# A change to a kernel

A Trainium2 kernel in Tile. Each change is traced through the code before it is run; then its result is given, and at the end why.

## The inputs

The reference program's inputs, by name, type and shape:

~~~text
x: float32 [16, 128, 256]
ctx_512: float32 [16, 128, 128]
itok_BxS2xS_0_7: int32 [16, 128, 128]
L0_attn_Wq: float32 [256, 256]
L0_attn_bq: float32 [256]
L0_attn_Wk: float32 [256, 256]
L0_attn_bk: float32 [256]
L0_attn_Wv: float32 [256, 256]
L0_attn_bv: float32 [256]
L0_attn_Wo: float32 [256, 256]
L0_attn_bo: float32 [256]
L0_xattn_proj_in: float32 [8, 512, 256]
L0_xattn_proj_out: float32 [8, 256, 512]
L0_ffn_weight: float32 [256, 256]
~~~

## The kernel

This version passes the check below.

~~~python
from contextlib import ExitStack
import concourse.bass as bass
import concourse.tile as tile
from concourse import mybir
from concourse.bass import ts
from concourse.masks import make_identity
from concourse._compat import with_exitstack
F32 = mybir.dt.float32
BF16 = mybir.dt.bfloat16
I32 = mybir.dt.int32
AF = mybir.ActivationFunctionType
ALU = mybir.AluOpType
AX = mybir.AxisListType
P = 128
MASKED = -1e30
TAKEN = -3e38
MAGIC = 12582912.0
def view(ap, offset, dims):
    return bass.AP(ap.tensor, ap.offset + offset, [ap.ap[0], *dims])
@with_exitstack
def decoder_kernel(ctx: ExitStack, tc: tile.TileContext, i: dict, out: bass.AP):
    nc = tc.nc
    NB, S, D = 16, 128, 256
    NH, DH, TOPK = 16, 16, 32
    E, DFF = 8, 512
    SIZES = (1, 1, 2, 2, 2, 2, 2, 2, 2)
    FIRST = [sum(SIZES[:t]) for t in range(len(SIZES))]
    NT = len(SIZES)
    TB = max(SIZES)
    T = TB * S
    DC = D // P
    FC = DFF // P
    HC = NH // DC
    NQ = S // 16
    SCALE = 1.0 / (DH ** 0.5)
    const = ctx.enter_context(tc.tile_pool(name="const", bufs=1))
    wts = ctx.enter_context(tc.tile_pool(name="wts", bufs=1))
    b1 = ctx.enter_context(tc.tile_pool(name="b1", bufs=1))
    b2 = ctx.enter_context(tc.tile_pool(name="b2", bufs=2))
    b3 = ctx.enter_context(tc.tile_pool(name="b3", bufs=3))
    PS = bass.MemoryType.PSUM
    ps = ctx.enter_context(tc.tile_pool(name="ps", bufs=4, space=PS))
    psh = ctx.enter_context(tc.tile_pool(name="psh", bufs=2, space=PS))
    pso = ctx.enter_context(tc.tile_pool(name="pso", bufs=2, space=PS))
    def psum(name, dtype=F32):
        return ps.tile([P, 512], dtype, tag="ps", name=name)
    def load(t, q):
        n, toks = SIZES[t], slice(FIRST[t] * S, (FIRST[t] + SIZES[t]) * S)
        xT = b2.tile([P, DC, T], F32, tag="xT", name=f"xT{t}")
        q.dma_start(xT[:, :, : n * S], i["xT"][:, toks].rearrange("(c p) s -> p c s", p=P))
        x = b3.tile([P, TB, D], F32, tag="x", name=f"x{t}")
        nc.sync.dma_start(x[:, :n], i["x"][toks, :].rearrange("(b p) d -> p b d", p=P))
        return xT, x
    def load_gates(t):
        n, bs = SIZES[t], slice(FIRST[t], FIRST[t] + SIZES[t])
        w = b3.tile([P, TB, S], F32, tag="ctx", name=f"ctx{t}")
        nc.sync.dma_start(w[:, :n], i["ctx_512"][bs].rearrange("b k s -> k b s"))
        k = b3.tile([P, TB, S], I32, tag="tok", name=f"tok{t}")
        nc.sync.dma_start(k[:, :n], i["itok"][bs].rearrange("b k s -> k b s"))
        return w, k
    def weight(name, loads):
        w = wts.tile([P, DC, D], F32, tag=name, name=name)
        src = i[name].rearrange("(c p) o -> p c o", p=P)
        for q, cols in loads:
            q.dma_start(w[:, :, cols], src[:, :, cols])
        return w
    bq = const.tile([P, DC], F32, name="bq")
    bk = const.tile([P, DC], F32, name="bk")
    nc.scalar.dma_start(bq, i["bq"])
    nc.scalar.dma_start(bk, i["bk"])
    wqT = weight("WqT", [(nc.sync, ts(0, P))])
    wkT = weight("WkT", [(nc.scalar, ts(0, P))])
    tc.keep_in_program_order(nc.scalar.preload_act_table_set("natural_log_exp_and_others"))
    loaded = load(0, nc.sync)
    for w, name in ((wqT, "WqT"), (wkT, "WkT")):
        nc.sync.dma_start(w[:, :, ts(1, P)], i[name].rearrange("(c p) o -> p c o", p=P)[:, :, ts(1, P)])
    wvT = weight("WvT", [(nc.sync, slice(0, D))])
    bv = const.tile([P, D], F32, name="bv")
    bo = const.tile([P, D], F32, name="bo")
    nc.scalar.dma_start(bv, i["bv"].partition_broadcast(P))
    nc.scalar.dma_start(bo, i["bo"].partition_broadcast(P))
    next_loaded = load(1, nc.sync)
    woT = weight("WoT", [(nc.sync, slice(0, D))])
    gates0 = load_gates(0)
    hada = wts.tile([P, P], F32, name="hada")
    wf = wts.tile([P, DC, D], F32, tag="Wf", name="Wf")
    w_in = wts.tile([P, E, DC, DFF], F32, name="w_in")
    w_out = wts.tile([P, E, FC, D], F32, name="w_out")
    def load_experts(es):
        for e in es:
            nc.sync.dma_start(w_in[:, e], i["w_in"][e].rearrange("(c p) d -> p c d", p=P))
            nc.sync.dma_start(w_out[:, e], i["w_out"][e].rearrange("(c p) d -> p c d", p=P))
    load_experts(range(0, 3))
    hmask = const.tile([P, HC], F32, name="hmask")
    nc.gpsimd.memset(hmask, 1.0)
    for base, step in ((0, 1), (DH - 1, -1)):
        nc.gpsimd.affine_select(
            out=hmask, in_=hmask, compare_op=ALU.is_ge, fill=0.0, base=base, pattern=[[-DH * step, HC]],
            channel_multiplier=step,
        )
    cm8 = const.tile([P, HC, 16], F32, name="cm8")
    nc.gpsimd.memset(cm8, 0.0)
    nc.gpsimd.affine_select(
        out=cm8, in_=cm8, compare_op=ALU.is_ge, fill=MASKED, base=0, pattern=[[-16, HC], [-1, 16]], channel_multiplier=1
    )
    nc.gpsimd.affine_select(
        out=cm8, in_=cm8, compare_op=ALU.is_ge, fill=0.0, base=0, pattern=[[-16, HC], [0, 16]], channel_multiplier=1
    )
    cmask = const.tile([P, 16], F32, name="cmask")
    nc.vector.tensor_reduce(cmask, cm8.rearrange("p h k -> p k h"), AX.X, ALU.add)
    ident = const.tile([P, P], F32, name="ident")
    make_identity(nc, ident)
    ident16 = const.tile([P, P], BF16, name="ident16")
    nc.gpsimd.tensor_copy(ident16, ident)
    def buffers(shape, n, name):
        return [const.tile(shape, F32, name=f"{name}{k}") for k in range(n)]
    wks = buffers([P, 768], 3, "wk")
    exs = buffers([P, 768], 2, "ex")
    pTs = buffers([P, HC, S], 2, "pT")
    vms = buffers([P, NH, 64], 4, "vm")
    qblks = buffers([P, TB, NQ, HC, 16], 2, "qblk")
    for eng, z in (
        (nc.vector, wks[0]), (nc.scalar, exs[0]), (nc.gpsimd, vms[0]), (nc.gpsimd, wks[1]), (nc.gpsimd, exs[1]),
        (nc.gpsimd, pTs[0]), (nc.gpsimd, vms[1]), (nc.gpsimd, pTs[1]), (nc.gpsimd, wks[2]),
        (nc.gpsimd, qblks[0][:, 1]), (nc.gpsimd, qblks[1][:, 1]), (nc.gpsimd, vms[2]), (nc.gpsimd, vms[3]),
    ):
        if eng is nc.scalar:
            eng.activation(z, wqT[:, 0, 0:1].to_broadcast(z.shape), AF.Copy, scale=0.0)
        else:
            eng.memset(z, 0.0)
    def room(n):
        return 64 * n if n < 4 else 256 + 128 * (n - 4)
    def keys(n):
        return slice(room(n), room(n) + 16 * (n + 1))
    def layernorm(dst, src, name):
        n = src.shape[1]
        mv = b2.tile([P, TB, 2], F32, tag="mv", name=f"mv_{name}")
        for b in range(n):
            st = b2.tile([P, 6], F32, tag="st", name=f"st_{name}_{b}")
            nc.vector.bn_stats(st, src[:, b])
            nc.vector.bn_aggr(mv[:, b], st)
        var = b2.tile([P, TB], F32, tag="var", name=f"var_{name}")[:, :n]
        nc.gpsimd.tensor_scalar(var, mv[:, :n, 1], 1e-5, None, ALU.add)
        rstd = b2.tile([P, TB], F32, tag="rstd", name=f"rstd_{name}")[:, :n]
        nc.scalar.activation(rstd, var, AF.Ln)
        nc.scalar.activation(rstd, rstd, AF.Exp, scale=-0.5)
        nc.gpsimd.tensor_tensor(var, var, rstd, ALU.mult)
        nc.gpsimd.tensor_tensor(var, var, rstd, ALU.mult)
        nc.gpsimd.tensor_scalar(var, var, -0.5, 1.5, ALU.mult, ALU.add)
        nc.gpsimd.tensor_tensor(rstd, rstd, var, ALU.mult)
        for b in range(n):
            nc.vector.tensor_scalar(
                dst[:, b], src[:, b], mv[:, b, 0:1], rstd[:, b : b + 1], ALU.subtract, ALU.mult
            )
    def queries_keys(t, c, xT):
        n = SIZES[t]
        pp = psum(f"pqk{t}_{c}").rearrange("p (w s) -> p w s", w=2)
        for j, w in enumerate((wqT, wkT)):
            for cc in range(DC):
                nc.tensor.matmul(
                    pp[:, j, : n * S], w[:, cc, ts(c, P)], xT[:, cc, : n * S], start=cc == 0, stop=cc == DC - 1
                )
        kT = b3.tile([P, TB, S], F32, tag="kT", name=f"kT{t}_{c}")
        qblk = qblks[(t * DC + c) % len(qblks)]
        ins = None
        if t == 0:
            for h in range(HC):
                nc.vector.tensor_scalar(
                    qblk[:, 0, :, h], pp[:, 0, :S].rearrange("p (m q) -> p m q", q=16), bq[:, c : c + 1],
                    hmask[:, h : h + 1], ALU.add, ALU.mult,
                )
        else:
            qT = b2.tile([P, TB, S], F32, tag="qT", name=f"qT{t}_{c}")
            nc.scalar.activation(
                qT[:, :n], pp[:, 0, : n * S].rearrange("p (b s) -> p b s", b=n), AF.Identity, bias=bq[:, c : c + 1]
            )
        nc.scalar.activation(
            kT[:, :n], pp[:, 1, : n * S].rearrange("p (b s) -> p b s", b=n), AF.Identity, bias=bk[:, c : c + 1]
        )
        if t:
            for h in range(HC):
                ins = nc.sync.dma_start(
                    qblk[ts(h, DH), :n, :, h].rearrange("p b m q -> p (b m) q"),
                    qT[ts(h, DH), :n].rearrange("p b (m q) -> p (b m) q", q=16),
                )
        return qblk, kT, ins
    def values(t, xT, x):
        for b in range(SIZES[t]):
            pv = psum(f"pv{t}_{b}")
            for c in range(DC):
                nc.tensor.matmul(pv[:, :D], xT[:, c, ts(b, S)], wvT[:, c], start=c == 0, stop=c == DC - 1)
            nc.vector.tensor_tensor(
                view(vms[(FIRST[t] + b) % len(vms)], 0, [[256, 4], [80, 4], [1, DH]]),
                pv[:, :D].rearrange("p (g h d) -> p g h d", g=4, h=4),
                bv.rearrange("p (g h d) -> p g h d", g=4, h=4),
                ALU.add,
            )
            nc.gpsimd.tensor_tensor(x[:, b], x[:, b], bo, ALU.add)
    def attn_scores(n, qblk, kT, b):
        hi, lo = psum(f"psh{n}"), psum(f"psl{n}")
        for m in range(NQ):
            dst = hi[:, ts(m - 4, 128)] if m >= 4 else lo[:, ts(m, 64)]
            nc.tensor.matmul(
                dst, qblk[:, b, m].rearrange("p h q -> p (h q)"), kT[:, b, : 128 if m >= 4 else 64], start=True, stop=True
            )
        sc = b2.tile([P, 768], F32, tag="sc", name=f"sc{n}")
        for cols, src, start, step in ((slice(0, 256), lo[:, :256], 0, 80), (slice(256, 768), hi, 320, 144)):
            nc.scalar.copy(sc[:, cols], src)
            d = view(sc, start, [[step, 4], [1, 16]])
            nc.gpsimd.tensor_tensor(d, d, cmask.unsqueeze(1).to_broadcast([P, 4, 16]), ALU.add)
        return sc
    def attn_weights(n, sc):
        wk, ex = wks[n % len(wks)], exs[n % len(exs)]
        m8 = b2.tile([P, NQ, TOPK], F32, tag="m8", name=f"m8{n}")
        nb = b2.tile([P, NQ], F32, tag="nb", name=f"nb{n}")
        z = b2.tile([P, NQ], F32, tag="z", name=f"z{n}")
        for r in range(TOPK // 8):
            left = wk if r else sc
            for m in range(0 if r == 0 else 2, NQ):
                nc.vector.max(m8[:, m, ts(r, 8)], left[:, keys(m)])
            if r == 0:
                nc.vector.tensor_scalar(nb, m8[:, :, 0], -SCALE, None, ALU.mult)
                for m in range(NQ):
                    nc.scalar.activation(
                        ex[:, keys(m)], sc[:, keys(m)], AF.Exp, bias=nb[:, m : m + 1], scale=SCALE,
                        accum_out=z[:, m : m + 1] if m < 2 else None,
                    )
            for m in range(2, NQ):
                nc.vector.match_replace(wk[:, keys(m)], m8[:, m, ts(r, 8)], left[:, keys(m)], TAKEN)
            yield
        d8 = b2.tile([P, NQ - 2, TOPK], F32, tag="d8", name=f"d8{n}")
        (nc.gpsimd if n > 3 else nc.vector).tensor_tensor(
            d8, m8[:, 2:], m8[:, 2:, 0:1].to_broadcast([P, NQ - 2, TOPK]), ALU.subtract
        )
        nc.scalar.activation(d8, d8, AF.Exp, scale=SCALE)
        nc.vector.tensor_reduce(z[:, 2:], d8, AX.X, ALU.add)
        rz = b2.tile([P, NQ], F32, tag="rz", name=f"rz{n}")
        nc.vector.reciprocal(rz, z)
        for m in range(2, NQ):
            nc.vector.tensor_scalar(
                wk[:, keys(m)], wk[:, keys(m)], TAKEN, rz[:, m : m + 1], ALU.is_equal, ALU.mult
            )
        nc.gpsimd.tensor_tensor(
            wk[:, 0:128].rearrange("p (m k) -> p m k", m=2),
            ex[:, 0:128].rearrange("p (m k) -> p m k", m=2),
            rz[:, 0:2].unsqueeze(2).to_broadcast([P, 2, 64]),
            ALU.mult,
        )
        nc.gpsimd.tensor_tensor(wk[:, 128:768], wk[:, 128:768], ex[:, 128:768], ALU.mult)
        yield
    def attn_apply(n, vm, oT, c, b):
        p = wks[n % len(wks)]
        hi, lo = psum(f"pth{n}"), psum(f"ptl{n}")
        for m in range(4):
            nc.tensor.transpose(lo[0:64, ts(m, P)], p[:, room(m) : room(m) + 64], ident)
        for m in range(4, NQ):
            nc.tensor.transpose(hi[:, ts(m - 4, P)], p[:, room(m) : room(m) + 128], ident)
        pT = pTs[n % len(pTs)]
        nc.scalar.copy(
            view(pT[0:64], 0, [[16, 4], [S, HC], [1, 16]]),
            lo[0:64].rearrange("p (m h q) -> p m h q", m=4, h=HC),
        )
        nc.scalar.copy(
            view(pT, 64, [[16, 4], [S, HC], [1, 16]]), hi.rearrange("p (m h q) -> p m h q", m=4, h=HC)
        )
        av = psum(f"pav{n}")
        for k in range(4):
            for g in range(2):
                h = 4 * g + k
                nc.tensor.matmul(
                    av[ts(g, 64), :S], vm[:, c * HC + h], pT[:, h], start=k == 0, stop=k == 3
                )
        nc.scalar.copy(oT[:, c, ts(b, S)], av[:, :S])
    def attn_end(t, oT, x):
        n = SIZES[t]
        r = b1.tile([P, TB, D], F32, tag="r", name=f"r1_{t}")
        py = psum(f"py{t}").rearrange("p (b d) -> p b d", b=TB)
        for b in range(n):
            for c in range(DC):
                nc.tensor.matmul(py[:, b], oT[:, c, ts(b, S)], woT[:, c], start=c == 0, stop=c == DC - 1)
        nc.vector.tensor_tensor(r[:, :n], py[:, :n], x[:, :n], ALU.add)
        x1 = b2.tile([P, TB, D], F32, tag="x1", name=f"x1_{t}")
        layernorm(x1[:, :n], r[:, :n], f"a{t}")
        return x1
    def transposed(t, x1):
        n = SIZES[t]
        x1T = b2.tile([P, DC, T], F32, tag="x1T", name=f"x1T{t}")
        pt = psum(f"px1{t}").rearrange("p (c s) -> p c s", c=DC)
        for b in range(n):
            for c in range(DC):
                nc.tensor.transpose(pt[:, c, ts(b, S)], x1[:, b, ts(c, P)], ident)
        nc.scalar.copy(x1T[:, :, : n * S], pt[:, :, : n * S])
        return x1T
    gates = {}
    def token_gates(t):
        n, (w, tok) = SIZES[t], gate_inputs.pop(t)
        tf = b1.tile([P, TB, S], F32, tag="tf", name=f"tf{t}")
        nc.gpsimd.tensor_copy(tf[:, :n], tok[:, :n])
        pg = psum(f"pg{t}").rearrange("p (a b s) -> p a b s", a=2, b=TB)
        for b in range(n):
            nc.tensor.transpose(pg[:, 0, b], w[:, b], ident)
            nc.tensor.transpose(pg[:, 1, b], tf[:, b], ident)
        wt = b1.tile([P, 2, TB, S], F32, tag="wt", name=f"wt{t}")
        nc.scalar.copy(wt[:, :, :n], pg[:, :, :n])
        gates[t] = gate = b2.tile([P, TB, E], F32, tag="gate", name=f"gate{t}")
        yield
        for e in range(E):
            for b in range(n):
                junk = b2.tile([P, S], F32, tag="junk", name=f"junk{t}_{b}_{e}")
                nc.vector.scalar_tensor_tensor(
                    junk, wt[:, 1, b], float(e), wt[:, 0, b], ALU.is_equal, ALU.mult,
                    accum_out=gate[:, b, e : e + 1],
                )
            if e % 2:
                yield
    def experts(t, x1, x1T, acc):
        n = SIZES[t]
        up_cost, down_cost = 0.2 + 0.8 * n, 1.8
        def down(e, hT):
            po = pso.tile([P, TB, D], F32, tag="po", name=f"po{t}_{e}")
            for b in range(n):
                for f in range(FC):
                    nc.tensor.matmul(
                        po[:, b], hT[:, f, ts(b, S)], w_out[:, e, f], start=f == 0, stop=f == FC - 1
                    )
                nc.vector.scalar_tensor_tensor(
                    acc[:, b], po[:, b], gates[t][:, b, e : e + 1], (acc if e else x1)[:, b], ALU.mult, ALU.add
                )
                yield down_cost
        waiting = None
        for e in range(E):
            hT = b2.tile([P, FC, T], F32, tag="hT", name=f"hT{t}_{e}")
            for k in range(FC // 2):
                ph = psh.tile([P, 2, T], F32, tag="ph", name=f"ph{t}_{e}_{k}")
                for f in range(2):
                    for c in range(DC):
                        nc.tensor.matmul(
                            ph[:, f, : n * S], w_in[:, e, c, ts(2 * k + f, P)], x1T[:, c, : n * S],
                            start=c == 0, stop=c == DC - 1,
                        )
                nc.scalar.activation(hT[:, ts(k, 2), : n * S], ph[:, :, : n * S], AF.Relu)
                yield up_cost
            if waiting:
                yield from down(*waiting)
            waiting = (e, hT)
            yield None
        yield from down(*waiting)
    def cost(n):
        return E * (2 * (0.2 + 0.8 * n) + 1.8 * n)
    wfT = wts.tile([P, DC, D], BF16, name="wfT")
    wfs = wts.tile([P, D], F32, name="wfs")
    def ternary():
        nc.sync.dma_start(hada, i["hada"][0:P, 0:P])
        nc.sync.dma_start(wf, i["Wf"].rearrange("(c p) o -> p c o", p=P))
        for c in range(DC):
            s = b2.tile([P, 1], F32, tag="ws", name=f"ws{c}")
            nc.vector.tensor_reduce(s, wf[:, c], AX.X, ALU.add, apply_absolute_value=True)
            nc.vector.tensor_scalar(s, s, 1.0 / D, 1e-5, ALU.mult, ALU.max)
            rs = b2.tile([P, 1], F32, tag="wrs", name=f"wrs{c}")
            nc.vector.reciprocal(rs, s)
            up = b1.tile([P, D], F32, tag="t1", name=f"wup{c}")
            nc.vector.tensor_scalar(up, wf[:, c], rs, 0.5, ALU.mult, ALU.is_gt)
            lo = b1.tile([P, D], F32, tag="t2", name=f"wlo{c}")
            nc.vector.tensor_scalar(lo, wf[:, c], rs, -0.5, ALU.mult, ALU.is_lt)
            tern = b1.tile([P, D], BF16, tag="tern", name=f"tern{c}")
            nc.vector.tensor_tensor(tern, up, lo, ALU.subtract)
            pt = psum(f"pwf{c}", BF16)
            for k in range(DC):
                nc.tensor.transpose(pt[:, ts(k, P)], tern[:, ts(k, P)], ident16)
            nc.scalar.copy(wfT[:, :, ts(c, P)], pt[:, :D].rearrange("p (c s) -> p c s", c=DC))
            pw = psum(f"pws{c}")
            nc.tensor.matmul(pw[:, :P], s.to_broadcast([P, P]), ident, start=True, stop=True)
            nc.scalar.copy(wfs[:, ts(c, P)], pw[:, :P])
    def ffn(t, b0, n, acc, last, tiles):
        tag = f"{t}_{b0}"
        eng = nc.vector if last else nc.gpsimd
        def tmp(name, tg, dtype=F32):
            if name not in tiles:
                tiles[name] = b1.tile([P, TB, D], dtype, tag=tg, name=f"{name}{t}")
            return tiles[name][:, b0 : b0 + n]
        x2 = tmp("x2", "x2")
        layernorm(x2, acc[:, b0 : b0 + n], f"e{tag}")
        sd = tmp("sd", "t1")
        for c, op in enumerate((ALU.add, ALU.subtract)):
            eng.tensor_tensor(sd[:, :, ts(c, P)], x2[:, :, 0:P], x2[:, :, P:D], op)
        yield
        pt = psum(f"psd{tag}").rearrange("p (b d) -> p b d", b=TB)
        for b in range(n):
            for c in range(DC):
                nc.tensor.transpose(pt[:, b, ts(c, P)], sd[:, b, ts(c, P)], ident)
        sdT = tmp("sdT", "t2")
        nc.scalar.copy(sdT, pt[:, :n])
        yield
        px = psum(f"pxh{tag}").rearrange("p (b d) -> p b d", b=TB)
        for b in range(n):
            for c in range(DC):
                nc.tensor.matmul(px[:, b, ts(c, P)], sdT[:, b, ts(c, P)], hada, start=True, stop=True)
        xh = tmp("xh", "xh")
        nc.scalar.copy(xh, px[:, :n])
        yield
        s = b2.tile([P, TB], F32, tag="qs", name=f"qs{tag}")[:, :n]
        nc.vector.tensor_reduce(s, xh, AX.X, ALU.max, apply_absolute_value=True)
        nc.vector.tensor_scalar(s, s, 1e-5, 1.0 / 7.0, ALU.max, ALU.mult)
        rs = b2.tile([P, TB], F32, tag="qrs", name=f"qrs{tag}")[:, :n]
        nc.vector.reciprocal(rs, s)
        q = tmp("q", "t1")
        for b in range(n):
            nc.vector.tensor_scalar(q[:, b], xh[:, b], rs[:, b : b + 1], MAGIC, ALU.mult, ALU.add)
        nc.vector.tensor_scalar(q, q, MAGIC, 7.0, ALU.subtract, ALU.min)
        qi = tmp("qi", "qi", BF16)
        nc.vector.tensor_scalar(qi, q, -8.0, None, ALU.max)
        yield
        pq = psum(f"pq{tag}", BF16).rearrange("p (b d) -> p b d", b=TB)
        for b in range(n):
            for c in range(DC):
                nc.tensor.transpose(pq[:, b, ts(c, P)], qi[:, b, ts(c, P)], ident16)
        qT = tmp("qiT", "qiT", BF16)
        nc.scalar.copy(qT, pq[:, :n])
        yield
        pf = psum(f"pf{tag}").rearrange("p (b d) -> p b d", b=TB)
        y = tmp("y", "t2")
        for b in range(n):
            for c in range(DC):
                nc.tensor.matmul(pf[:, b], qT[:, b, ts(c, P)], wfT[:, c], start=c == 0, stop=c == DC - 1)
            nc.vector.scalar_tensor_tensor(y[:, b], pf[:, b], s[:, b : b + 1], wfs, ALU.mult, ALU.mult)
        eng.tensor_tensor(x2, y, x2, ALU.add)
        layernorm(y, x2, f"f{tag}")
        toks = slice((FIRST[t] + b0) * S, (FIRST[t] + b0 + n) * S)
        nc.sync.dma_start(out[toks, :].rearrange("(b p) d -> p b d", p=P), y)
        yield
    units = [(t, c, b) for t in range(NT) for c in range(DC) for b in range(SIZES[t])]
    inputs, qk, outs, scores = {0: loaded, 1: next_loaded}, {}, {}, {}
    gate_inputs = {0: gates0}
    small, todo = [], []
    projected = []
    def project(u):
        if u >= len(units) or units[u][:2] in projected:
            return
        t, c, _ = units[u]
        projected.append((t, c))
        *qk[t, c], ins = queries_keys(t, c, inputs[t][0])
        if c == 0:
            values(t, *inputs[t])
        if c == 0 and 0 < t < NT - 1:
            inputs[t + 1] = load(t + 1, nc.sync)
        if (t, c) == (1, 1):
            with tc.issue_after(ins.ins):
                load_experts(range(3, E))
        if c == DC - 1 and t < NT - 1:
            gate_inputs[t + 1] = load_gates(t + 1)
    def score(u):
        if u < len(units):
            t, c, b = units[u]
            scores[u] = attn_scores(u, *qk[t, c], b)
    def attention():
        project(0)
        score(0)
        project(1)
        before = [lambda: None, lambda: None]
        for u, (t, c, b) in enumerate(units):
            if (c, b) == (0, 0):
                outs[t] = b2.tile([P, DC, T], F32, tag="oT", name=f"oT{t}")
            if u < DC * SIZES[0]:
                project(u + 2)
            if u == 1:
                score(2)
            else:
                before.insert(2, lambda: (project(u + 2), score(u + 1)))
            for k, _ in enumerate(attn_weights(u, scores.pop(u))):
                yield
                if k < len(before):
                    before[k]()
            last = c == DC - 1 and b == SIZES[t] - 1
            before = after(u, t, c, b, last)
            if last:
                small.append((t, token_gates(t)))
        for step in before:
            step()
    def after(u, t, c, b, last):
        at = {}
        def products():
            attn_apply(u, vms[(FIRST[t] + b) % len(vms)], outs[t], c, b)
        def end():
            at["x1"] = attn_end(t, outs[t], inputs[t][1])
        def turn():
            todo.append((t, at["x1"], transposed(t, at["x1"])))
        return [products, end, turn] if last else [products, lambda: None]
    def rest():
        ready = None
        for t in range(NT):
            while not todo:
                yield None
            _, x1, x1T = todo.pop(0)
            while small and small[0][0] <= t:
                for _ in small.pop(0)[1]:
                    pass
            acc = b2.tile([P, TB, D], F32, tag="acc", name=f"acc{t}")
            for c in experts(t, x1, x1T, acc):
                if c is None:
                    if ready:
                        next(ready, None)
                else:
                    yield c
            if t < NT - 1:
                ready = ffn(t, 0, SIZES[t], acc, False, {})
        tiles = {}
        ends = [ffn(t, b, 1, acc, True, tiles) for b in range(SIZES[t])]
        while ends:
            for f in list(ends):
                if next(f, 0) == 0:
                    ends.remove(f)
        yield 0.0
    def pace(k):
        k -= steps_of[0]
        got = 0.0
        for t in range(1, NT):
            part = min(max(k, 0), steps_of[t])
            got += cost(SIZES[t - 1]) * part / steps_of[t]
            k -= steps_of[t]
        return got
    work = rest()
    done = 0.0
    steps_of = [5 * DC * n for n in SIZES]
    count = 0
    for _ in attention():
        count += 1
        if small and next(small[0][1], 0) == 0:
            small.pop(0)
        while done < pace(count - 4):
            c = next(work)
            if c is None:
                break
            done += c
        if count == 20:
            ternary()
    for _ in work:
        pass
def kernel(**inputs):
    import numpy as np
    import concourse.bacc as bacc
    from concourse.bass_utils import run_bass_kernel_spmd
    a = {k: np.asarray(v) for k, v in inputs.items()}
    D, P_ = 256, 128
    x = a["x"].reshape(-1, D)
    h = np.array([[1.0]])
    while h.shape[0] < D:
        h = np.block([[h, h], [h, -h]])
    laid = {
        "x": x,
        "xT": x.T,
        "ctx_512": a["ctx_512"],
        "itok": a["itok_BxS2xS_0_7"],
        "WqT": a["L0_attn_Wq"].T,
        "WkT": a["L0_attn_Wk"].T,
        "WvT": a["L0_attn_Wv"].T,
        "WoT": a["L0_attn_Wo"].T,
        "bq": a["L0_attn_bq"].reshape(2, P_).T,
        "bk": a["L0_attn_bk"].reshape(2, P_).T,
        "bv": a["L0_attn_bv"],
        "bo": a["L0_attn_bo"],
        "w_in": a["L0_xattn_proj_in"].transpose(0, 2, 1),
        "w_out": a["L0_xattn_proj_out"].transpose(0, 2, 1),
        "Wf": a["L0_ffn_weight"],
        "hada": (h / np.sqrt(D)).astype(np.float32),
    }
    nc = bacc.Bacc("TRN2", target_bir_lowering=False, num_devices=1)
    arrays, args = {}, {}
    for name, v in laid.items():
        v = np.ascontiguousarray(v)
        arrays[f"in_{name}"] = v
        args[name] = nc.dram_tensor(f"in_{name}", v.shape, mybir.dt.from_np(v.dtype), kind="ExternalInput").ap()
    out = nc.dram_tensor("out_y", x.shape, F32, kind="ExternalOutput").ap()
    with tile.TileContext(nc) as tc:
        decoder_kernel(tc, args, out)
    r = run_bass_kernel_spmd(nc, [arrays], core_ids=[0])
    return r.results[0]["out_y"].reshape(a["x"].shape)
~~~

## The check

Each version is built for the chip and then run in the instruction-level simulator with its race detector on. The run must end, and the outputs must be finite and agree with the reference within bounds. A version can fail by a data race, a semaphore race, a deadlock, NaN or inf, wrong values, a read of memory that it has not written, or a refusal by the build. The simulator fills memory that was never written with NaN and refuses most reads of bytes that still belong to an earlier tile. Tile gives a tile its slot at its first write; tiles of one tag take their slots in the order in which the code first writes them, while other ready work may be reordered; a deadlock over slots is found when the kernel is built.

## Change 1, to the kernel above

~~~diff
--- before.py
+++ after.py
@@ -132,7 +132,7 @@
         return 64 * n if n < 4 else 256 + 128 * (n - 4)
     def keys(n):
         return slice(room(n), room(n) + 16 * (n + 1))
-    def layernorm(dst, src, name):
+    def layernorm(dst, src, name, eng=nc.gpsimd):
         n = src.shape[1]
         mv = b2.tile([P, TB, 2], F32, tag="mv", name=f"mv_{name}")
         for b in range(n):
@@ -140,14 +140,14 @@
             nc.vector.bn_stats(st, src[:, b])
             nc.vector.bn_aggr(mv[:, b], st)
         var = b2.tile([P, TB], F32, tag="var", name=f"var_{name}")[:, :n]
-        nc.gpsimd.tensor_scalar(var, mv[:, :n, 1], 1e-5, None, ALU.add)
+        eng.tensor_scalar(var, mv[:, :n, 1], 1e-5, None, ALU.add)
         rstd = b2.tile([P, TB], F32, tag="rstd", name=f"rstd_{name}")[:, :n]
         nc.scalar.activation(rstd, var, AF.Ln)
         nc.scalar.activation(rstd, rstd, AF.Exp, scale=-0.5)
-        nc.gpsimd.tensor_tensor(var, var, rstd, ALU.mult)
-        nc.gpsimd.tensor_tensor(var, var, rstd, ALU.mult)
-        nc.gpsimd.tensor_scalar(var, var, -0.5, 1.5, ALU.mult, ALU.add)
-        nc.gpsimd.tensor_tensor(rstd, rstd, var, ALU.mult)
+        eng.tensor_tensor(var, var, rstd, ALU.mult)
+        eng.tensor_tensor(var, var, rstd, ALU.mult)
+        eng.tensor_scalar(var, var, -0.5, 1.5, ALU.mult, ALU.add)
+        eng.tensor_tensor(rstd, rstd, var, ALU.mult)
         for b in range(n):
             nc.vector.tensor_scalar(
                 dst[:, b], src[:, b], mv[:, b, 0:1], rstd[:, b : b + 1], ALU.subtract, ALU.mult
@@ -163,7 +163,7 @@
         kT = b3.tile([P, TB, S], F32, tag="kT", name=f"kT{t}_{c}")
         qblk = qblks[(t * DC + c) % len(qblks)]
         ins = None
-        if t == 0:
+        if (t, c) == (0, 0):
             for h in range(HC):
                 nc.vector.tensor_scalar(
                     qblk[:, 0, :, h], pp[:, 0, :S].rearrange("p (m q) -> p m q", q=16), bq[:, c : c + 1],
@@ -177,7 +177,7 @@
         nc.scalar.activation(
             kT[:, :n], pp[:, 1, : n * S].rearrange("p (b s) -> p b s", b=n), AF.Identity, bias=bk[:, c : c + 1]
         )
-        if t:
+        if (t, c) != (0, 0):
             for h in range(HC):
                 ins = nc.sync.dma_start(
                     qblk[ts(h, DH), :n, :, h].rearrange("p b m q -> p (b m) q"),
@@ -200,7 +200,7 @@
         hi, lo = psum(f"psh{n}"), psum(f"psl{n}")
         for m in range(NQ):
             dst = hi[:, ts(m - 4, 128)] if m >= 4 else lo[:, ts(m, 64)]
-            nc.tensor.matmul(
+            ins = nc.tensor.matmul(
                 dst, qblk[:, b, m].rearrange("p h q -> p (h q)"), kT[:, b, : 128 if m >= 4 else 64], start=True, stop=True
             )
         sc = b2.tile([P, 768], F32, tag="sc", name=f"sc{n}")
@@ -208,7 +208,7 @@
             nc.scalar.copy(sc[:, cols], src)
             d = view(sc, start, [[step, 4], [1, 16]])
             nc.gpsimd.tensor_tensor(d, d, cmask.unsqueeze(1).to_broadcast([P, 4, 16]), ALU.add)
-        return sc
+        return sc, ins
     def attn_weights(n, sc):
         wk, ex = wks[n % len(wks)], exs[n % len(exs)]
         m8 = b2.tile([P, NQ, TOPK], F32, tag="m8", name=f"m8{n}")
@@ -240,15 +240,16 @@
             nc.vector.tensor_scalar(
                 wk[:, keys(m)], wk[:, keys(m)], TAKEN, rz[:, m : m + 1], ALU.is_equal, ALU.mult
             )
-        nc.gpsimd.tensor_tensor(
+        eng = nc.gpsimd if n > 1 else nc.vector
+        eng.tensor_tensor(
             wk[:, 0:128].rearrange("p (m k) -> p m k", m=2),
             ex[:, 0:128].rearrange("p (m k) -> p m k", m=2),
             rz[:, 0:2].unsqueeze(2).to_broadcast([P, 2, 64]),
             ALU.mult,
         )
-        nc.gpsimd.tensor_tensor(wk[:, 128:768], wk[:, 128:768], ex[:, 128:768], ALU.mult)
-        yield
-    def attn_apply(n, vm, oT, c, b):
+        eng.tensor_tensor(wk[:, 128:768], wk[:, 128:768], ex[:, 128:768], ALU.mult)
+        yield
+    def attn_turn(n):
         p = wks[n % len(wks)]
         hi, lo = psum(f"pth{n}"), psum(f"ptl{n}")
         for m in range(4):
@@ -263,6 +264,8 @@
         nc.scalar.copy(
             view(pT, 64, [[16, 4], [S, HC], [1, 16]]), hi.rearrange("p (m h q) -> p m h q", m=4, h=HC)
         )
+    def attn_apply(n, vm, oT, c, b):
+        pT = pTs[n % len(pTs)]
         av = psum(f"pav{n}")
         for k in range(4):
             for g in range(2):
@@ -317,14 +320,14 @@
         n = SIZES[t]
         up_cost, down_cost = 0.2 + 0.8 * n, 1.8
         def down(e, hT):
-            po = pso.tile([P, TB, D], F32, tag="po", name=f"po{t}_{e}")
             for b in range(n):
+                po = pso.tile([P, 512], F32, tag="po", name=f"po{t}_{e}_{b}")[:, :D]
                 for f in range(FC):
                     nc.tensor.matmul(
-                        po[:, b], hT[:, f, ts(b, S)], w_out[:, e, f], start=f == 0, stop=f == FC - 1
+                        po, hT[:, f, ts(b, S)], w_out[:, e, f], start=f == 0, stop=f == FC - 1
                     )
                 nc.vector.scalar_tensor_tensor(
-                    acc[:, b], po[:, b], gates[t][:, b, e : e + 1], (acc if e else x1)[:, b], ALU.mult, ALU.add
+                    acc[:, b], po, gates[t][:, b, e : e + 1], (acc if e else x1)[:, b], ALU.mult, ALU.add
                 )
                 yield down_cost
         waiting = None
@@ -379,7 +382,7 @@
                 tiles[name] = b1.tile([P, TB, D], dtype, tag=tg, name=f"{name}{t}")
             return tiles[name][:, b0 : b0 + n]
         x2 = tmp("x2", "x2")
-        layernorm(x2, acc[:, b0 : b0 + n], f"e{tag}")
+        layernorm(x2, acc[:, b0 : b0 + n], f"e{tag}", eng)
         sd = tmp("sd", "t1")
         for c, op in enumerate((ALU.add, ALU.subtract)):
             eng.tensor_tensor(sd[:, :, ts(c, P)], x2[:, :, 0:P], x2[:, :, P:D], op)
@@ -424,7 +427,7 @@
                 nc.tensor.matmul(pf[:, b], qT[:, b, ts(c, P)], wfT[:, c], start=c == 0, stop=c == DC - 1)
             nc.vector.scalar_tensor_tensor(y[:, b], pf[:, b], s[:, b : b + 1], wfs, ALU.mult, ALU.mult)
         eng.tensor_tensor(x2, y, x2, ALU.add)
-        layernorm(y, x2, f"f{tag}")
+        layernorm(y, x2, f"f{tag}", eng)
         toks = slice((FIRST[t] + b0) * S, (FIRST[t] + b0 + n) * S)
         nc.sync.dma_start(out[toks, :].rearrange("(b p) d -> p b d", p=P), y)
         yield
@@ -439,7 +442,7 @@
         t, c, _ = units[u]
         projected.append((t, c))
         *qk[t, c], ins = queries_keys(t, c, inputs[t][0])
-        if c == 0:
+        if c == 0 and t:
             values(t, *inputs[t])
         if c == 0 and 0 < t < NT - 1:
             inputs[t + 1] = load(t + 1, nc.sync)
@@ -451,7 +454,10 @@
     def score(u):
         if u < len(units):
             t, c, b = units[u]
-            scores[u] = attn_scores(u, *qk[t, c], b)
+            scores[u], ins = attn_scores(u, *qk[t, c], b)
+            if u == 0:
+                with tc.issue_after(ins.ins):
+                    values(0, *inputs[0])
     def attention():
         project(0)
         score(0)
@@ -484,7 +490,8 @@
             at["x1"] = attn_end(t, outs[t], inputs[t][1])
         def turn():
             todo.append((t, at["x1"], transposed(t, at["x1"])))
-        return [products, end, turn] if last else [products, lambda: None]
+        steps = [lambda: attn_turn(u), products]
+        return steps + [end, turn] if last else steps
     def rest():
         ready = None
         for t in range(NT):
~~~

### Trace

1. Hunks in order.
 - `layernorm` gains `eng=nc.gpsimd`; it touches `var` and `rstd`, both in SBUF.
 - `queries_keys`: both tests change from `t == 0` / `t` to `(t, c) == (0, 0)` / its negation. Touches `qblks`, tag `qT`, the Sync DMAs and the PSUM tile `pqk0_1`.
 - `attn_scores` also returns its last matmul.
 - `attn_weights` uses Vector for the two final products when `n` is 0 or 1; touches `wk`, `ex`, `rz`.
 - The old `attn_apply` splits into `attn_turn` (transposes, `pT` copies) and `attn_apply` (the `pav` products).
 - `down` takes one `po` tile `[P, 512]` per `b`, tag `po`, 2 slots.
 - `ffn` passes `eng` to both layernorms.
 - `project(0)` no longer runs `values(0, ...)`; `score(0)` does, under `tc.issue_after`.
 - `after` returns `[turn, products]` or `[turn, products, end, turn]`.

2. `layernorm` with Vector. Operands are `mv[:, :n, 1]`, `var` and `rstd`, all SBUF fp32, and all start at partition 0, so no two inputs start in different quadrants. The same-engine read-after-write chain is ordered by the waits that Tile generates. `eng` is Vector only where `last` is true. Legal.

3. `queries_keys` for (0, 0): `qblk = qblks[0]`. The `HC` = 8 `tensor_scalar` calls write `qblk[:, 0, :, h]` over all 128 partitions for each h, giving (q + bq) * hmask, with zeros outside head h. All of `qblks[0][:, 0]` is written before `score(0)`.

4. `queries_keys` for (0, 1): the index is (0*2+1) % 2 = 1, so `qblk = qblks[1]`. The Vector branch is now skipped. `qT[:, :1]` is written by the ScalarE activation from `pp[:, 0, :128]`. The DMAs then write `qblk[ts(h, DH), :n, :, h]`, that is partitions 16h to 16h+15 of head column h, b = 0. Does anything write the other 112 partitions of each head column at b = 0?

5. Writers of `qblks[1]`. The zeroing list holds `(nc.gpsimd, qblks[0][:, 1])` and `(nc.gpsimd, qblks[1][:, 1])`, the b = 1 halves only. No `qblks[k][:, 0]` appears there, and the diff leaves the list alone. `buffers` only makes the tiles. Before the change, b = 0 of `qblks[1]` got its zeros from the masked `tensor_scalar` of unit (0, 1), because the test was `t == 0`. That full write was the only source of those zeros, and it is gone. Per partition, b = 0 holds NQ*HC*16 = 1024 elements; the DMAs fill 8*16 = 128 of them, and 896 have no writer.

6. The reader. For unit 1 (0, 1, 0), `attn_scores` issues `nc.tensor.matmul(dst, qblk[:, b, m].rearrange("p h q -> p (h q)"), kT[:, b, ...])` with b = 0. For m = 0 the stationary operand is `[128, 128]`: column h*16+q over all 128 partitions. Only rows 16h to 16h+15 of that column have been written. The contraction covers all 128 rows, so every output column sums 112 products with never-written operands. `kT` is finite, but the bytes hold NaN, and multiplication by any key value does not remove it.

7. Could the bytes belong to something that wrote them earlier? `qblks` come from pool `const` with `bufs=1`, each under its own name, so the slot is not shared with another tile. Could a later unit fill them? Units with t ≥ 1 also use only the diagonal DMAs, so (1, 1) and (2, 1) read the same unwritten bytes. The failure does not depend on the schedule: `score(1)` runs at u = 0 through the inserted step and the matmul depends on those DMAs only.

8. `attn_weights` on Vector for n = 0, 1: `wk`, `ex` and a broadcast `rz`, all SBUF fp32 from partition 0. Tile tracks the edges from the `is_equal` writes and the Exp activations. Legal.

9. The split of `attn_apply`. For unit u, `attn_turn(u)` writes `pTs[u % 2]` at k = 0 of unit u+1, and products reads it at k = 1. The next writer of the same buffer is the turn of u+2, two units later. `wks` has 3 buffers and the transposes of u come before unit u+3 rewrites its buffer. Inside `after`, `u` is a parameter, so the lambda binds the right unit.

10. Step count. A last unit's list becomes `[turn, products, project/score, end, turn]`, 5 entries. `attn_weights` yields 4 + 1 = 5 times, k = 0..4, so every entry is called. After the last unit the loop `for step in before` runs the four.

11. Order of `end` against the loads. At u = 2, `project(4)` is (2, 0) and emits `load(3)` before `attn_end(0)`, which reads `x0`. Tag `x` has 3 slots, so `x3` needs the slot of `x0`. Does that close a cycle? `attn_end(0)` needs `oT0`, `woT`, a `ps` slot and `x0`. The `ps` tiles ahead of `py0` are `pqk2_0`, `pv2_*`, `psh3` and `psl3`; they need `xT2`, `x2` and the `qblks[1]` DMAs of (1, 1), and none of them waits for `x3`. The add then releases `x0`. The load waits longer, but no cycle forms from the printed lines.

12. `values(0)` after `score(0)`: `vms[0]` is written at u = 0 start, read by products at u = 1; `x0` gets `bo` before `attn_end(0)`. `issue_after` adds edges only on the TensorE queue, from a matmul already issued. Harmless.

13. `po`: `[P, 512]` fp32 is 2 KiB, one bank, same as the old `[P, 2, 256]`. The slice `[:, :D]` holds 256 columns; start is set at f = 0 and stop at f = 3. With the PSUM tags 4 + 2 + 2 = 8 banks, the total is unchanged. `acc` accumulates per `b` as before.

14. Weighing. The only fault found is the missing zeros at `qblks[1][:, 0]`. It is certain and is met at unit 1's first score matmul, before any output. The event is a read of memory that was never written; a report as NaN is the near alternative. The slot question of step 11 is the next riskiest place and appears closed. The forecast is a failure at that read.

Verdict before the run: it reads memory that it has not written, or goes out of bounds (chance of passing: 3 in 100).

### Result

The version read memory that it had not written, or went out of bounds.

~~~text
RuntimeError: Attempt to read data for sbuf tensor qblk1_151 (id: 41) accessed memory that's partially uninitialized
~~~

## Trying a fix

Step 5 found it: the message's `qblk1_151` is `qblks[1]`, read with 896 of 1024 elements per partition unwritten at b = 0; 151 and 41 are only labels. A zero write of that half must precede the DMAs; `qblks[0][:, 0]` keeps its masked write.

~~~diff
--- before.py
+++ after.py
@@ -121,5 +121,6 @@
     qblks = buffers([P, TB, NQ, HC, 16], 2, "qblk")
     for eng, z in (
-        (nc.vector, wks[0]), (nc.scalar, exs[0]), (nc.gpsimd, vms[0]), (nc.gpsimd, wks[1]), (nc.gpsimd, exs[1]),
+        (nc.vector, wks[0]), (nc.scalar, exs[0]), (nc.gpsimd, qblks[1][:, 0]),
+        (nc.gpsimd, vms[0]), (nc.gpsimd, wks[1]), (nc.gpsimd, exs[1]),
         (nc.gpsimd, pTs[0]), (nc.gpsimd, vms[1]), (nc.gpsimd, pTs[1]), (nc.gpsimd, wks[2]),
         (nc.gpsimd, qblks[0][:, 1]), (nc.gpsimd, qblks[1][:, 1]), (nc.gpsimd, vms[2]), (nc.gpsimd, vms[3]),
~~~

The added memset covers all 1024 elements of `qblks[1][:, 0]`, and Tile orders the diagonal DMAs after it. Later units rewrite only those diagonals, so the zeros last. No space is added, and the operand has the shape of the existing `qblks[1][:, 1]` memset. The risk left is a fault hidden until now, chiefly the slot of `x3` against the later `attn_end(0)`; no cycle shows there. Chance of passing: 93 in 100.

The patched version passed the check.

The run bears out the missing zeros and shows no second fault under the check; the patched version was not run on a chip. The patch cures the fault: the off-diagonal elements now hold real zeros, which the product needs. It keeps every line of the change and adds only one Pool memset that the DMAs must follow. No other half needs mending: `qblks[0][:, 0]` is still written whole at (0, 0).

## Why change 1 failed

The rule is in the code and the message: every byte a matmul contracts over must be written. In the passing kernel, the eight `tensor_scalar` calls of unit (0, 1), multiplied by `hmask`, wrote the whole of that half, zeros included. A chip can be harmed too, by the code's arithmetic: whatever the SBUF bytes in 112 rows of each column hold would enter the scores (not run).

The trace in hindsight. The forecast of the change was right, by the real cause. Steps 4 to 6 decided it, and their counts hold.

Step 7 is false in "the matmul depends on those DMAs only": it also needs `kT`, written by a ScalarE activation, and a `ps` slot. Step 11 is false in "The `ps` tiles ahead of `py0` are" only the four names it lists: `pth1`, `ptl1`, `pav1` and `pg0` also come before it. It is also false in that the tiles it lists need `x2`: in that stretch only the Pool add of `bo` touches `x2`, and no PSUM tile waits for it. None of this touches the finding.

The patched version keeps every changed line, so its pass closes for the check the doubts on `x` slots, the `attn_turn` split, `po` and the late `values(0)`.

To carry over. When a write of a whole buffer is replaced by writes of only a part of it, such as DMAs that fill only the diagonal blocks, check for each buffer and each half that something else writes the rest, with the values its readers need, before the first read that covers it.
